# A change to a kernel

A Trainium2 kernel in raw Bass. Each change is traced through the code before it is run; then its result is given, and at the end why.

## The kernel

This version passes the check below.

~~~python
from contextlib import ExitStack
import concourse.bass as bass
import concourse.mybir as mybir
import numpy as np
F32 = mybir.dt.float32
F32R = mybir.dt.float32r
I32 = mybir.dt.int32
ALU = mybir.AluOpType
ACT = mybir.ActivationFunctionType
F, D, P = 32, 64, 128
BATCH, BLK = 2048, 512
NBLK = BATCH // BLK
TB = BLK // P
DUO = 2 * D
NPAIR = F * (F - 1) // 2
NM = F // 2
GROUPS = list(range(F - 2, -1, -1))
DUOS = [(i, m) for i in GROUPS for m in sorted(range((i + 1) // 2, NM), reverse=i == 0)]
NDUO = len(DUOS)
NUNIT = NDUO // 2
NQUAD = NDUO // 4
QCH = 16
NCH = NQUAD // QCH
NGRP = len(GROUPS)
FIRST = {i: next(d for d, (g, _) in enumerate(DUOS) if g == i) for i in GROUPS}
LAST = {i: max(d for d, (g, _) in enumerate(DUOS) if g == i) for i in GROUPS}
LAST_UNIT = {m: max(d for d, (_, k) in enumerate(DUOS) if k == m) // 2 for m in range(NM)}
NROWS = 4
NWRAW = 2
NPROD = 4
NLEFT = 3
NTWICE = 3
LAG = 4
W_AHEAD = 3
W_PART = 4 * QCH
def pair_index(i, j):
    return i * F - i * (i + 1) // 2 + (j - i - 1)
def halves(d):
    i, m = DUOS[d]
    return [pair_index(i, j) if j > i else None for j in (2 * m, 2 * m + 1)]
EMPTY = [d for d in range(NDUO) if halves(d)[0] is None]
def quad_runs(n):
    runs = []
    for c, p in enumerate(h for d in range(4 * n, 4 * n + 4) for h in halves(d)):
        if p is None:
            continue
        if runs and runs[-1][0] + runs[-1][2] == c and runs[-1][1] + runs[-1][2] == p:
            runs[-1][2] += 1
        else:
            runs.append([c, p, 1])
    return [(c * D, p, k) for c, p, k in runs]
def quad_spans(n):
    spans = []
    for c, _, k in quad_runs(n):
        if spans and spans[-1][1] == c:
            spans[-1][1] = c + k * D
        else:
            spans.append([c, c + k * D])
    return spans
def z_row(d):
    return d // (4 * QCH), 32 * (d % 4) + 2 * (d // 4 % QCH)
def twice_slots():
    slots, place = {}, 0
    for i in GROUPS:
        slots[i] = place % NTWICE
        place += 2 if i in (8, 5) else 1
    return slots
SLOT = twice_slots()
def before_in_ring(slots, order, x):
    at = order.index(x)
    for k in range(at - 1, at - 1 - len(order), -1):
        if slots[order[k]] == slots[x]:
            return (0 if k >= 0 else -1), order[k]
def block_steps():
    before = {d: [] for d in range(NDUO)}
    at = 0
    for i in GROUPS[2:]:
        _, user = before_in_ring(SLOT, GROUPS, i)
        free = FIRST[min(i + 2, F - 2)] if user != i + 2 else FIRST[i + 1]
        if i % 2 == 1:
            at_lo = min(at + 4, FIRST[i])
            before[at_lo].append(("lo", i // 2, 0))
            free = max(free, min(at_lo + 4, FIRST[i]))
        at = max(at, free)
        before[at].append(("f", i, 0))
        if i % 2 == 0 and i > 0:
            before[at].append(("x", i // 2 - 1, 0))
    for at, kind, v in ((4, "x", NM - 1), (6, "lo", NM - 1), (8, "f", F - 2), (8, "x", NM - 2),
                        (11, "lo", NM - 2), (13, "f", F - 3)):
        before[FIRST[0] + at].append((kind, v, 1))
    steps = []
    for d in range(NDUO):
        steps += before[d] + [("left", d, 0)]
        n, rest = divmod(d - 3 - LAG, 4)
        if rest == 0:
            steps.append(("sum", n % NQUAD, 0 if n >= 0 else -1))
    return steps
PROLOGUE = [("x", NM - 1, 0), ("lo", NM - 1, 0), ("f", F - 2, 0),
            ("x", NM - 2, 0), ("lo", NM - 2, 0), ("f", F - 3, 0)]
STEPS = block_steps()
def steps_of(first, last):
    steps = [s for s in STEPS if not (first and s[2] < 0) and not (last and s[2] > 0)]
    if last:
        steps += [(kind, v, 0) for kind, v, o in STEPS if o < 0]
    return (PROLOGUE if first else []) + steps
F_COUNT = {i: F - 1 - i for i in GROUPS}
X_COUNT = {m: NM - m for m in range(NM)}
def wait(engine, semaphore, value):
    if not isinstance(value, int) or value > 0:
        engine.wait_ge(semaphore, value)
def over_blocks(engine, body):
    body(0, True, False)
    with engine.Fori(1, NBLK - 1) as b:
        body(b, False, False)
    body(NBLK - 1, False, True)
def build(nc, t):
    H1, H2 = t["W_top2"].shape
    ND = t["dense_ctx"].shape[1]
    K1, K2 = H1 // P, H2 // P
    tables = [t[f"tbl_{f}"] for f in range(F)]
    w_top1 = t["W_top1"]
    z_dram = nc.dram_tensor("z_dram", (NBLK, P, NCH, BLK), F32, kind="Internal").ap()
    w1_dram = nc.dram_tensor("w1_dram", (P, NCH, H1), F32, kind="Internal").ap()
    with ExitStack() as ctx:
        sb = lambda name, shape, dt=F32: ctx.enter_context(nc.sbuf_tensor(name, shape, dt))
        ps = lambda name, shape: ctx.enter_context(nc.psum_tensor(name, shape, F32))
        sem = lambda name: ctx.enter_context(nc.semaphore(name))
        ident = sb("ident", [P, P])
        pick = sb("pick", [P, 64])
        w_raw = sb("w_raw", [P, NWRAW, 4 * DUO])
        xT = sb("xT", [P, NM, BLK])
        x_parts = sb("x_parts", [P, 2, BLK], F32R)
        x_twice = sb("x_twice", [P, NTWICE, 2, BLK], F32R)
        rows = sb("rows", [P, NROWS, TB, 2, D])
        prod = sb("prod", [P, NPROD, 2, BLK])
        z_out = sb("z_out", [P, BLK])
        ids_now = sb("ids_now", [P, TB, F], I32)
        with nc.sbuf_tensor("w_split_a", [P, W_PART, DUO], F32R) as w_a, \
                nc.sbuf_tensor("w_split_b", [P, NDUO - W_PART, DUO], F32R) as w_b:
            pass
        w1 = sb("w1", [P, NCH, H1])
        w2 = sb("w2", [P, K1, H2])
        w1d = sb("w1d", [ND, H1])
        w3 = sb("w3", [P, K2])
        b1 = sb("b1", [P, K1])
        b2 = sb("b2", [P, K2])
        dense = sb("dense", [P, BATCH // P, ND])
        zT = [sb(f"zT{b}", [P, NCH, BLK]) for b in range(NBLK)]
        h1T = sb("h1T", [P, 2, K1, BLK])
        h2T = sb("h2T", [P, 2, K2, BLK])
        denseT = sb("denseT", [ND, BATCH])
        y_sb = sb("y_sb", [1, BATCH])
        N_TOP_IN = 7
        def w_cols(d, a, e):
            part, d = (w_a, d) if d < W_PART else (w_b, d - W_PART)
            return part[:, :, :].rearrange("p d c -> p (d c)")[:, DUO * d + a:DUO * d + e]
        left = ps("left", [P, 2 * NLEFT, BLK])
        z_ps = ps("z_ps", [P, BLK])
        x_ps = ps("x_ps", [P, BLK])
        h1_ps, h2_ps, y_ps, d_ps = left[:, 0:2, :], left[:, 2:4, :], left[0:1, 4, :], x_ps[0:ND, :]
        ids_loaded = sem("ids_loaded")
        const_set = sem("const_set")
        consts = sem("consts")
        w_zeroed = sem("w_zeroed")
        rows_loaded = [sem(f"rows_loaded{r}") for r in range(NROWS)]
        w_loaded = [sem(f"w_loaded{r}") for r in range(NWRAW)]
        w_hi = sem("w_hi")
        w_ready = sem("w_ready")
        pairs_begun = sem("pairs_begun")
        x_in_psum = sem("x_in_psum")
        x_ready = sem("x_ready")
        x_hi = sem("x_hi")
        x_lo = sem("x_lo")
        f_ready = sem("f_ready")
        left_done = sem("left_done")
        prod_ready = sem("prod_ready")
        sum_done = sem("sum_done")
        z_copied = sem("z_copied")
        z_stored = sem("z_stored")
        w1_moved = sem("w1_moved")
        top_in = sem("top_in")
        zT_in = [sem(f"zT_in{b}") for b in range(NBLK)]
        d_in_psum = sem("d_in_psum")
        d_ready = sem("d_ready")
        h1_in_psum = sem("h1_in_psum")
        h1_ready = sem("h1_ready")
        h2_in_psum = sem("h2_in_psum")
        h2_ready = sem("h2_ready")
        y_in_psum = sem("y_in_psum")
        y_ready = sem("y_ready")
        y_out = sem("y_out")
        block = ctx.enter_context(nc.Block())
        @block.sync
        def _(sp):
            def store_z(b, c):
                sp.wait_ge(z_copied, NCH * b + c + 1)
                sp.dma_start(z_dram[b, :, c, :], z_out[:, :]).then_inc(z_stored, 16)
            for n in range(NQUAD):
                if n >= NWRAW:
                    sp.wait_ge(w_ready, n - NWRAW + 1)
                for c, p, k in quad_runs(n):
                    for half in (0, D):
                        sp.dma_start(w_raw[half:half + D, n % NWRAW, c:c + k * D].rearrange("d (p e) -> d p e", e=D),
                                     t["L0_rec_W"][p:p + k, :, :].rearrange("p d e -> d p e")).then_inc(w_loaded[n % NWRAW], 16)
                if n % QCH == 8 and n > QCH:
                    store_z(0, n // QCH - 1)
            store_z(0, NCH - 1)
            sp.wait_ge(w_zeroed, 1)
            zeros = w_cols(EMPTY[0], 0, D)[0:8, :].bitcast(F32)
            for c in range(NCH):
                for d in range(4 * QCH * c, 4 * QCH * (c + 1)):
                    _, r = z_row(d)
                    lower, upper = halves(d)
                    if lower is None:
                        sp.dma_start(w1_dram[r, c, :].rearrange("(a n) -> a n", n=D), zeros).then_inc(w1_moved, 16)
                        sp.dma_start(w1_dram[r + 1:r + 2, c, :], w_top1[upper:upper + 1, :]).then_inc(w1_moved, 16)
                    else:
                        sp.dma_start(w1_dram[r:r + 2, c, :], w_top1[lower:lower + 2, :]).then_inc(w1_moved, 16)
                store_z(1, c)
            with sp.Fori(2, NBLK - 1) as b:
                for c in range(NCH):
                    store_z(b, c)
            store_z(NBLK - 1, 0)
            sp.wait_ge(left_done, NDUO * (NBLK - 1) + W_PART)
            sp.wait_ge(w1_moved, 16 * (NDUO + len(EMPTY)))
            sp.wait_ge(z_stored, 16 * NCH * (NBLK - 1))
            sp.dma_start(w1[:, :, :], w1_dram[:, :, :]).then_inc(top_in, 16)
            sp.dma_start(w2[:, :, :], t["W_top2"].rearrange("(k p) n -> p k n", p=P)).then_inc(top_in, 16)
            sp.dma_start(w1d[:, :], w_top1[NPAIR:NPAIR + ND, :]).then_inc(top_in, 16)
            sp.dma_start(dense[:, :, :], t["dense_ctx"].rearrange("(t p) k -> p t k", p=P)).then_inc(top_in, 16)
            sp.dma_start(b1[:, :], t["b_top1"].rearrange("(k p) -> p k", p=P), allow_slow_non_contiguous=True).then_inc(top_in, 16)
            sp.dma_start(b2[:, :], t["b_top2"].rearrange("(k p) -> p k", p=P), allow_slow_non_contiguous=True).then_inc(top_in, 16)
            sp.dma_start(w3[:, :], t["W_top3"].rearrange("(k p) o -> p (k o)", p=P), allow_slow_non_contiguous=True).then_inc(top_in, 16)
            for b in range(2):
                sp.dma_start(zT[b][:, :, :], z_dram[b, :, :, :]).then_inc(zT_in[b], 16)
            for c in range(1, NCH - 1):
                store_z(NBLK - 1, c)
            sp.wait_ge(left_done, NDUO * NBLK)
            for b in range(2, NBLK - 1):
                sp.dma_start(zT[b][:, :, :], z_dram[b, :, :, :]).then_inc(zT_in[b], 16)
            store_z(NBLK - 1, NCH - 1)
            sp.wait_ge(z_stored, 16 * NCH * NBLK)
            sp.dma_start(zT[NBLK - 1][:, :, :], z_dram[NBLK - 1, :, :, :]).then_inc(zT_in[NBLK - 1], 16)
            sp.wait_ge(y_ready, NBLK)
            sp.dma_start(t["y"].rearrange("b o -> o b"), y_sb[:, :]).then_inc(y_out, 16)
            sp.wait_ge(y_out, 16)
        @block.gpsimd
        def _(pool):
            nc.gpsimd.memset(ident[:, :], 0.0).then_inc(const_set, 1)
            nc.gpsimd.memset(pick[:, :], 0.0).then_inc(const_set, 1)
            pool.wait_ge(const_set, 2)
            nc.gpsimd.affine_select(out=ident[:, :], in_=ident[:, :], compare_op=ALU.not_equal, fill=1.0,
                                    base=0, pattern=[[-1, P]], channel_multiplier=1).then_inc(consts, 1)
            pool.wait_ge(consts, 1)
            nc.gpsimd.memset(pick[0:D, 30:31], 1.0).then_inc(consts, 1)
            pool.wait_ge(consts, 2)
            nc.gpsimd.memset(pick[D:P, 31:32], 1.0).then_inc(consts, 1)
            ids = t["ids"].rearrange("(t p) f -> p t f", p=P)
            def body(b):
                for r in range(NROWS):
                    wait(pool, rows_loaded[r], 16 * 2 * TB * (NM // NROWS) * b)
                pool.dma_start(ids_now[:, :, :], ids[:, bass.ds(b * TB, TB), :]).then_inc(ids_loaded, 16)
                pool.wait_ge(ids_loaded, 16 * b + 16)
                for s in range(NM):
                    m = NM - 1 - s
                    r = s % NROWS
                    wait(pool, x_in_psum, NM * b + s - NROWS + 1)
                    pool.sem_inc(pairs_begun, 1)
                    for f in (2 * m + 1, 2 * m):
                        for k in range(TB):
                            pool.indirect_dma_start(
                                rows[:, r, k, f % 2, :], None, tables[f],
                                bass.IndirectOffsetOnAxis(ap=ids_now[:, k, f:f + 1], axis=0),
                            ).then_inc(rows_loaded[r], 16)
            body(0)
            with pool.Fori(1, NBLK) as b:
                body(b)
        @block.scalar
        def _(act):
            def split_w(n):
                loads = sum(2 * len(quad_runs(k)) for k in range(n % NWRAW, n + 1, NWRAW))
                act.wait_ge(w_loaded[n % NWRAW], 16 * loads)
                for a, e in quad_spans(n):
                    last = nc.scalar.activation(w_cols(4 * n, a, e), w_raw[:, n % NWRAW, a:e], ACT.Copy)
                last.then_inc(w_hi, 1)
            def body(b0, first, final):
                w_next = 0
                for kind, v, o in steps_of(first, final):
                    b = b0 + o
                    if first and kind == "left" and v % 4 == 0:
                        while w_next < min(NQUAD, v // 4 + W_AHEAD):
                            split_w(w_next)
                            w_next += 1
                    if kind == "x":
                        wait(act, x_in_psum, NM * b + X_COUNT[v])
                        wait(act, prod_ready, NUNIT * b - NUNIT + LAST_UNIT[v] + 1)
                        nc.scalar.activation(xT[:, v, :], x_ps[:, :], ACT.Copy).then_inc(x_ready, 1)
                        wait(act, f_ready, NGRP * b + F_COUNT.get(2 * v + 2, 0))
                        nc.scalar.activation(x_parts[:, 0, :], x_ps[:, :], ACT.Copy).then_inc(x_hi, 1)
                    if kind == "f":
                        wait(act, x_lo, NM * b + X_COUNT[v // 2])
                        ob, user = before_in_ring(SLOT, GROUPS, v)
                        wait(act, left_done, NDUO * (b + ob) + LAST[user] + 1)
                        parts = x_parts[D * (v % 2):D * (v % 2) + D, :, :]
                        nc.scalar.activation(x_twice[0:D, SLOT[v], :, :], parts, ACT.Copy)
                        nc.scalar.activation(x_twice[D:P, SLOT[v], :, :], parts, ACT.Copy).then_inc(f_ready, 1)
                    if kind == "sum" and v % QCH == QCH - 1:
                        c = v // QCH
                        wait(act, sum_done, NQUAD * b + v + 1)
                        wait(act, z_stored, 16 * (NCH * b + c))
                        nc.scalar.activation(z_out[:, :], z_ps[:, :], ACT.Copy).then_inc(z_copied, 1)
            over_blocks(act, body)
            for b in range(NBLK):
                act.wait_ge(d_in_psum, b + 1)
                nc.scalar.activation(denseT[:, b * BLK:(b + 1) * BLK], d_ps, ACT.Copy).then_inc(d_ready, 1)
            act.wait_ge(top_in, 16 * N_TOP_IN)
            for b in range(NBLK):
                for q in range(K1):
                    act.wait_ge(h1_in_psum, K1 * b + q + 1)
                    if b >= 2:
                        act.wait_ge(h2_in_psum, K2 * (b - 1))
                    nc.scalar.activation(h1T[:, b % 2, q, :], h1_ps[:, (K1 * b + q) % 2, :], ACT.Relu,
                                         bias=b1[:, q:q + 1]).then_inc(h1_ready, 1)
                for q in range(K2):
                    act.wait_ge(h2_in_psum, K2 * b + q + 1)
                    if b >= 2:
                        act.wait_ge(y_in_psum, b - 1)
                    nc.scalar.activation(h2T[:, b % 2, q, :], h2_ps[:, (K2 * b + q) % 2, :], ACT.Relu,
                                         bias=b2[:, q:q + 1]).then_inc(h2_ready, 1)
                act.wait_ge(y_in_psum, b + 1)
                nc.scalar.activation(y_sb[:, b * BLK:(b + 1) * BLK], y_ps, ACT.Copy).then_inc(y_ready, 1)
        @block.vector
        def _(dve):
            for d in EMPTY:
                last = nc.vector.memset(w_cols(d, 0, D).bitcast(F32), 0.0)
            last.then_inc(w_zeroed, 1)
            def split_w(n):
                dve.wait_ge(w_hi, n + 1)
                for a, e in quad_spans(n):
                    cols = w_cols(4 * n, a, e)[D:P, :]
                    last = nc.vector.tensor_tensor(cols, w_raw[D:P, n % NWRAW, a:e], cols, ALU.subtract)
                last.then_inc(w_ready, 1)
            def body(b0, first, final):
                w_next = 0
                for kind, v, o in steps_of(first, final):
                    b = b0 + o
                    if first and kind == "left" and v % 4 == 0:
                        while w_next < min(NQUAD, v // 4 + W_AHEAD):
                            split_w(w_next)
                            w_next += 1
                    if kind == "lo":
                        wait(dve, x_hi, NM * b + X_COUNT[v])
                        nc.vector.tensor_tensor(x_parts[:, 1, :], x_ps[:, :], x_parts[:, 0, :],
                                                ALU.subtract).then_inc(x_lo, 1)
                    if kind == "left" and v % 2 == 1:
                        u = v // 2
                        m0, m1 = DUOS[v - 1][1], DUOS[v][1]
                        wait(dve, left_done, NDUO * b + v + 1)
                        wait(dve, x_ready, NM * b + X_COUNT[min(m0, m1)])
                        wait(dve, sum_done, NQUAD * b + (u - NPROD) // 2 + 1)
                        if m0 == m1:
                            other = xT[:, m0:m0 + 1, :].to_broadcast([P, 2, BLK])
                        else:
                            step = m1 - m0
                            other = xT[:, m0:m1 + 1:step, :] if step > 0 else xT[:, m0:m1 - 1 if m1 else None:step, :]
                        nc.vector.tensor_tensor(prod[:, u % NPROD, :, :], left[:, 2 * (u % NLEFT):2 * (u % NLEFT) + 2, :],
                                                other, ALU.mult).then_inc(prod_ready, 1)
            over_blocks(dve, body)
        @block.tensor
        def _(pe):
            pe.wait_ge(consts, 3)
            def body(b0, first, final):
                for kind, v, o in steps_of(first, final):
                    b = b0 + o
                    if kind == "x":
                        s = NM - 1 - v
                        wait(pe, rows_loaded[s % NROWS], 16 * 2 * TB * (NM // NROWS * b + s // NROWS + 1))
                        wait(pe, x_ready, NM * b + X_COUNT[v] - 1)
                        wait(pe, x_lo, NM * b + X_COUNT[v] - 1)
                        for k in range(TB):
                            both = rows[:, s % NROWS, k, :, :].rearrange("p f d -> p (f d)")
                            last = nc.tensor.transpose(x_ps[:, k * P:(k + 1) * P], both, ident[:, :])
                        last.then_inc(x_in_psum, 1)
                    if kind == "left":
                        i, u = DUOS[v][0], v // 2
                        if v == FIRST[i]:
                            wait(pe, f_ready, NGRP * b + F_COUNT[i])
                        if first and v % 4 == 0:
                            pe.wait_ge(w_ready, v // 4 + 1)
                        if v % 2 == 0:
                            ob, user = before_in_ring([k % NLEFT for k in range(NUNIT)], list(range(NUNIT)), u)
                            wait(pe, prod_ready, NUNIT * (b + ob) + user + 1)
                        place = 2 * (u % NLEFT) + v % 2
                        for part in range(2):
                            last = nc.tensor.matmul(left[:, place, :], w_cols(v, 0, DUO),
                                                    x_twice[:, SLOT[i], part, :], start=part == 0, stop=part == 1)
                        last.then_inc(left_done, 1)
                    if kind == "sum":
                        wait(pe, prod_ready, NUNIT * b + 2 * v + 2)
                        k = v % QCH
                        if k == 0:
                            wait(pe, z_copied, NCH * b + v // QCH)
                        for q in range(4):
                            last = nc.tensor.matmul(z_ps[32 * q:32 * q + 32, :], pick[:, 30 - 2 * k:62 - 2 * k],
                                                    prod[:, (2 * v + q // 2) % NPROD, q % 2, :],
                                                    start=k == 0, stop=k == QCH - 1)
                        last.then_inc(sum_done, 1)
            over_blocks(pe, body)
            pe.wait_ge(top_in, 16 * N_TOP_IN)
            for b in range(NBLK):
                if b:
                    pe.wait_ge(d_ready, b)
                for k in range(TB):
                    last = nc.tensor.transpose(d_ps[:, k * P:(k + 1) * P], dense[:, TB * b + k, :], ident[:, :])
                last.then_inc(d_in_psum, 1)
            pe.wait_ge(d_ready, NBLK)
            for b in range(NBLK):
                pe.wait_ge(zT_in[b], 16)
                for q in range(K1):
                    n = K1 * b + q
                    if n >= 2:
                        pe.wait_ge(h1_ready, n - 1)
                    for c in range(NCH):
                        nc.tensor.matmul(h1_ps[:, n % 2, :], w1[:, c, q * P:(q + 1) * P], zT[b][:, c, :],
                                         start=c == 0, stop=False)
                    nc.tensor.matmul(h1_ps[:, n % 2, :], w1d[:, q * P:(q + 1) * P], denseT[:, b * BLK:(b + 1) * BLK],
                                     start=False, stop=True).then_inc(h1_in_psum, 1)
                pe.wait_ge(h1_ready, K1 * (b + 1))
                for q in range(K2):
                    n = K2 * b + q
                    if n >= 2:
                        pe.wait_ge(h2_ready, n - 1)
                    for c in range(K1):
                        last = nc.tensor.matmul(h2_ps[:, n % 2, :], w2[:, c, q * P:(q + 1) * P], h1T[:, b % 2, c, :],
                                                start=c == 0, stop=c == K1 - 1)
                    last.then_inc(h2_in_psum, 1)
                pe.wait_ge(h2_ready, K2 * (b + 1))
                if b:
                    pe.wait_ge(y_ready, b)
                for c in range(K2):
                    last = nc.tensor.matmul(y_ps, w3[:, c:c + 1], h2T[:, b % 2, c, :], start=c == 0, stop=c == K2 - 1)
                last.then_inc(y_in_psum, 1)
def kernel(**inputs):
    import concourse.bacc as bacc
    from concourse.bass_utils import run_bass_kernel_spmd
    nc = bacc.Bacc("TRN2", target_bir_lowering=False, num_devices=1)
    arrays, tensors = {}, {}
    for name, value in inputs.items():
        a = np.ascontiguousarray(value)
        arrays[f"in_{name}"] = a
        tensors[name] = nc.dram_tensor(f"in_{name}", a.shape, mybir.dt.from_np(a.dtype), kind="ExternalInput").ap()
    tensors["y"] = nc.dram_tensor("out_y", (BATCH, 1), F32, kind="ExternalOutput").ap()
    build(nc, tensors)
    result = run_bass_kernel_spmd(nc, [arrays], core_ids=[0])
    return result.results[0]["out_y"]
~~~

## The check

Each version is built for the chip and then run in the instruction-level simulator with its race detector on. The run must end, and the outputs must be finite and agree with the reference within bounds. A version can fail by a data race, a semaphore race, a deadlock, NaN or inf, wrong values, a read of memory that it has not written, or a refusal by the build. The simulator fills memory that was never written with NaN and refuses most reads of bytes that still belong to an earlier tile.

## Change 1, to the kernel above

~~~diff
--- before.py
+++ after.py
@@ -32,16 +32,19 @@
 NTWICE = 3
 LAG = 4
 W_AHEAD = 3
-W_PART = 4 * QCH
+W_PART = 3 * 4 * QCH
+W_VECTOR = 32
+F_VECTOR = 22
 def pair_index(i, j):
     return i * F - i * (i + 1) // 2 + (j - i - 1)
 def halves(d):
     i, m = DUOS[d]
     return [pair_index(i, j) if j > i else None for j in (2 * m, 2 * m + 1)]
 EMPTY = [d for d in range(NDUO) if halves(d)[0] is None]
-def quad_runs(n):
+def loads(n):
+    order = sorted(range(4 * n, 4 * n + 4), key=lambda d: DUOS[d][1]) if DUOS[4 * n][0] == 0 else range(4 * n, 4 * n + 4)
     runs = []
-    for c, p in enumerate(h for d in range(4 * n, 4 * n + 4) for h in halves(d)):
+    for c, p in enumerate(h for d in order for h in halves(d)):
         if p is None:
             continue
         if runs and runs[-1][0] + runs[-1][2] == c and runs[-1][1] + runs[-1][2] == p:
@@ -49,13 +52,16 @@
         else:
             runs.append([c, p, 1])
     return [(c * D, p, k) for c, p, k in runs]
-def quad_spans(n):
+def pieces(n):
+    if DUOS[4 * n][0] == 0:
+        return [(DUO * k + D * (halves(4 * n + k)[0] is None), DUO * (3 - k) + D * (halves(4 * n + k)[0] is None),
+                 DUO - D * (halves(4 * n + k)[0] is None)) for k in range(4)]
     spans = []
-    for c, _, k in quad_runs(n):
-        if spans and spans[-1][1] == c:
-            spans[-1][1] = c + k * D
+    for c, _, k in loads(n):
+        if spans and spans[-1][0] + spans[-1][2] == c:
+            spans[-1][2] += k * D
         else:
-            spans.append([c, c + k * D])
+            spans.append([c, c, k * D])
     return spans
 def z_row(d):
     return d // (4 * QCH), 32 * (d % 4) + 2 * (d // 4 % QCH)
@@ -103,8 +109,11 @@
     if last:
         steps += [(kind, v, 0) for kind, v, o in STEPS if o < 0]
     return (PROLOGUE if first else []) + steps
+F_UPPER = {m: max(0, min(F - 1 - F_VECTOR, F - 1 - (2 * m + 2))) for m in range(NM)}
 F_COUNT = {i: F - 1 - i for i in GROUPS}
 X_COUNT = {m: NM - m for m in range(NM)}
+X_AT = {v: sum(k == "left" for k, _, _ in STEPS[:at]) for at, (kind, v, o) in enumerate(STEPS) if (kind, o) == ("x", 0)}
+TOP_STEPS = [(1, 0), (1, 1), (2, 0), (1, 2), (2, 1), (3, 0), (1, 3), (2, 2), (3, 1), (2, 3), (3, 2), (3, 3)]
 def wait(engine, semaphore, value):
     if not isinstance(value, int) or value > 0:
         engine.wait_ge(semaphore, value)
@@ -121,6 +130,8 @@
     w_top1 = t["W_top1"]
     z_dram = nc.dram_tensor("z_dram", (NBLK, P, NCH, BLK), F32, kind="Internal").ap()
     w1_dram = nc.dram_tensor("w1_dram", (P, NCH, H1), F32, kind="Internal").ap()
+    dense_dram = nc.dram_tensor("dense_dram", (ND, NBLK, BLK), F32, kind="Internal").ap()
+    assert ND == len(EMPTY)
     with ExitStack() as ctx:
         sb = lambda name, shape, dt=F32: ctx.enter_context(nc.sbuf_tensor(name, shape, dt))
         ps = lambda name, shape: ctx.enter_context(nc.psum_tensor(name, shape, F32))
@@ -140,24 +151,24 @@
             pass
         w1 = sb("w1", [P, NCH, H1])
         w2 = sb("w2", [P, K1, H2])
-        w1d = sb("w1d", [ND, H1])
         w3 = sb("w3", [P, K2])
         b1 = sb("b1", [P, K1])
         b2 = sb("b2", [P, K2])
-        dense = sb("dense", [P, BATCH // P, ND])
-        zT = [sb(f"zT{b}", [P, NCH, BLK]) for b in range(NBLK)]
+        zT = sb("zT", [P, NBLK, NCH, BLK])
         h1T = sb("h1T", [P, 2, K1, BLK])
         h2T = sb("h2T", [P, 2, K2, BLK])
-        denseT = sb("denseT", [ND, BATCH])
         y_sb = sb("y_sb", [1, BATCH])
-        N_TOP_IN = 7
+        N_TOP_IN = 5
         def w_cols(d, a, e):
             part, d = (w_a, d) if d < W_PART else (w_b, d - W_PART)
             return part[:, :, :].rearrange("p d c -> p (d c)")[:, DUO * d + a:DUO * d + e]
         left = ps("left", [P, 2 * NLEFT, BLK])
         z_ps = ps("z_ps", [P, BLK])
         x_ps = ps("x_ps", [P, BLK])
-        h1_ps, h2_ps, y_ps, d_ps = left[:, 0:2, :], left[:, 2:4, :], left[0:1, 4, :], x_ps[0:ND, :]
+        h1_ps, h2_ps, y_ps = left[:, 0:2, :], left[:, 2:4, :], left[0:1, 4, :]
+        dense = z_out[:, 0:BATCH // P * ND].rearrange("p (t k) -> p t k", k=ND)
+        dense_ps = left[0:ND, 0:NBLK, :]
+        denseT = prod[0:ND, 2:4, :, :].rearrange("k a b n -> k (a b) n")
         ids_loaded = sem("ids_loaded")
         const_set = sem("const_set")
         consts = sem("consts")
@@ -180,8 +191,12 @@
         w1_moved = sem("w1_moved")
         top_in = sem("top_in")
         zT_in = [sem(f"zT_in{b}") for b in range(NBLK)]
-        d_in_psum = sem("d_in_psum")
-        d_ready = sem("d_ready")
+        dense_in = sem("dense_in")
+        dense_in_psum = sem("dense_in_psum")
+        denseT_ready = sem("denseT_ready")
+        dense_stored = sem("dense_stored")
+        dense_rows_in = sem("dense_rows_in")
+        f_upper = sem("f_upper")
         h1_in_psum = sem("h1_in_psum")
         h1_ready = sem("h1_ready")
         h2_in_psum = sem("h2_in_psum")
@@ -195,24 +210,28 @@
             def store_z(b, c):
                 sp.wait_ge(z_copied, NCH * b + c + 1)
                 sp.dma_start(z_dram[b, :, c, :], z_out[:, :]).then_inc(z_stored, 16)
+            sp.dma_start(ids_now[:, :, :], t["ids"].rearrange("(t p) f -> p t f", p=P)[:, 0:TB, :]).then_inc(ids_loaded, 16)
+            sp.dma_start(dense[:, :, :], t["dense_ctx"].rearrange("(t p) k -> p t k", p=P)).then_inc(dense_in, 16)
             for n in range(NQUAD):
+                if n == NWRAW:
+                    sp.wait_ge(denseT_ready, 1)
+                    sp.dma_start(dense_dram[:, :, :], denseT).then_inc(dense_stored, 16)
                 if n >= NWRAW:
                     sp.wait_ge(w_ready, n - NWRAW + 1)
-                for c, p, k in quad_runs(n):
+                for c, p, k in loads(n):
                     for half in (0, D):
                         sp.dma_start(w_raw[half:half + D, n % NWRAW, c:c + k * D].rearrange("d (p e) -> d p e", e=D),
                                      t["L0_rec_W"][p:p + k, :, :].rearrange("p d e -> d p e")).then_inc(w_loaded[n % NWRAW], 16)
                 if n % QCH == 8 and n > QCH:
                     store_z(0, n // QCH - 1)
             store_z(0, NCH - 1)
-            sp.wait_ge(w_zeroed, 1)
-            zeros = w_cols(EMPTY[0], 0, D)[0:8, :].bitcast(F32)
             for c in range(NCH):
                 for d in range(4 * QCH * c, 4 * QCH * (c + 1)):
                     _, r = z_row(d)
                     lower, upper = halves(d)
                     if lower is None:
-                        sp.dma_start(w1_dram[r, c, :].rearrange("(a n) -> a n", n=D), zeros).then_inc(w1_moved, 16)
+                        k = NPAIR + EMPTY.index(d)
+                        sp.dma_start(w1_dram[r:r + 1, c, :], w_top1[k:k + 1, :]).then_inc(w1_moved, 16)
                         sp.dma_start(w1_dram[r + 1:r + 2, c, :], w_top1[upper:upper + 1, :]).then_inc(w1_moved, 16)
                     else:
                         sp.dma_start(w1_dram[r:r + 2, c, :], w_top1[lower:lower + 2, :]).then_inc(w1_moved, 16)
@@ -220,27 +239,31 @@
             with sp.Fori(2, NBLK - 1) as b:
                 for c in range(NCH):
                     store_z(b, c)
-            store_z(NBLK - 1, 0)
+            for c in range(NCH - 1):
+                store_z(NBLK - 1, c)
             sp.wait_ge(left_done, NDUO * (NBLK - 1) + W_PART)
             sp.wait_ge(w1_moved, 16 * (NDUO + len(EMPTY)))
             sp.wait_ge(z_stored, 16 * NCH * (NBLK - 1))
+            sp.wait_ge(dense_stored, 16)
             sp.dma_start(w1[:, :, :], w1_dram[:, :, :]).then_inc(top_in, 16)
+            for b in range(NBLK - 1):
+                sp.dma_start(zT[:, b, :, :], z_dram[b, :, :, :]).then_inc(zT_in[b], 16)
             sp.dma_start(w2[:, :, :], t["W_top2"].rearrange("(k p) n -> p k n", p=P)).then_inc(top_in, 16)
-            sp.dma_start(w1d[:, :], w_top1[NPAIR:NPAIR + ND, :]).then_inc(top_in, 16)
-            sp.dma_start(dense[:, :, :], t["dense_ctx"].rearrange("(t p) k -> p t k", p=P)).then_inc(top_in, 16)
             sp.dma_start(b1[:, :], t["b_top1"].rearrange("(k p) -> p k", p=P), allow_slow_non_contiguous=True).then_inc(top_in, 16)
             sp.dma_start(b2[:, :], t["b_top2"].rearrange("(k p) -> p k", p=P), allow_slow_non_contiguous=True).then_inc(top_in, 16)
             sp.dma_start(w3[:, :], t["W_top3"].rearrange("(k p) o -> p (k o)", p=P), allow_slow_non_contiguous=True).then_inc(top_in, 16)
-            for b in range(2):
-                sp.dma_start(zT[b][:, :, :], z_dram[b, :, :, :]).then_inc(zT_in[b], 16)
-            for c in range(1, NCH - 1):
-                store_z(NBLK - 1, c)
-            sp.wait_ge(left_done, NDUO * NBLK)
-            for b in range(2, NBLK - 1):
-                sp.dma_start(zT[b][:, :, :], z_dram[b, :, :, :]).then_inc(zT_in[b], 16)
+            def dense_rows(b, e):
+                for k, d in enumerate(EMPTY):
+                    c, r = z_row(d)
+                    sp.dma_start(zT[r:r + 1, b:e, c, :], dense_dram[k:k + 1, b:e, :]).then_inc(dense_rows_in, 16)
+            for b in range(NBLK - 1):
+                sp.wait_ge(zT_in[b], 16)
+            dense_rows(0, NBLK - 1)
             store_z(NBLK - 1, NCH - 1)
             sp.wait_ge(z_stored, 16 * NCH * NBLK)
-            sp.dma_start(zT[NBLK - 1][:, :, :], z_dram[NBLK - 1, :, :, :]).then_inc(zT_in[NBLK - 1], 16)
+            sp.dma_start(zT[:, NBLK - 1, :, :], z_dram[NBLK - 1, :, :, :]).then_inc(zT_in[NBLK - 1], 16)
+            sp.wait_ge(zT_in[NBLK - 1], 16)
+            dense_rows(NBLK - 1, NBLK)
             sp.wait_ge(y_ready, NBLK)
             sp.dma_start(t["y"].rearrange("b o -> o b"), y_sb[:, :]).then_inc(y_out, 16)
             sp.wait_ge(y_out, 16)
@@ -256,14 +279,27 @@
             pool.wait_ge(consts, 2)
             nc.gpsimd.memset(pick[D:P, 31:32], 1.0).then_inc(consts, 1)
             ids = t["ids"].rearrange("(t p) f -> p t f", p=P)
-            def body(b):
-                for r in range(NROWS):
-                    wait(pool, rows_loaded[r], 16 * 2 * TB * (NM // NROWS) * b)
-                pool.dma_start(ids_now[:, :, :], ids[:, bass.ds(b * TB, TB), :]).then_inc(ids_loaded, 16)
+            def split_w(n):
+                pool.wait_ge(w_ready, n)
+                pool.wait_ge(w_hi, n + 1)
+                for to, at, k in pieces(n):
+                    cols = w_cols(4 * n, to, to + k)[D:P, :]
+                    last = nc.gpsimd.tensor_tensor(cols, w_raw[D:P, n % NWRAW, at:at + k], cols, ALU.subtract)
+                last.then_inc(w_ready, 1)
+            def body(b, first):
+                w_next = W_VECTOR
+                if not first:
+                    for r in range(NROWS):
+                        pool.wait_ge(rows_loaded[r], 16 * 2 * TB * (NM // NROWS) * b)
+                    pool.dma_start(ids_now[:, :, :], ids[:, bass.ds(b * TB, TB), :]).then_inc(ids_loaded, 16)
                 pool.wait_ge(ids_loaded, 16 * b + 16)
                 for s in range(NM):
                     m = NM - 1 - s
                     r = s % NROWS
+                    if first and s >= NROWS:
+                        while w_next < (X_AT.get(m + NROWS, 0) - 1) // 4 + W_AHEAD:
+                            split_w(w_next)
+                            w_next += 1
                     wait(pool, x_in_psum, NM * b + s - NROWS + 1)
                     pool.sem_inc(pairs_begun, 1)
                     for f in (2 * m + 1, 2 * m):
@@ -272,16 +308,19 @@
                                 rows[:, r, k, f % 2, :], None, tables[f],
                                 bass.IndirectOffsetOnAxis(ap=ids_now[:, k, f:f + 1], axis=0),
                             ).then_inc(rows_loaded[r], 16)
-            body(0)
+                while first and w_next < NQUAD:
+                    split_w(w_next)
+                    w_next += 1
+            body(0, True)
             with pool.Fori(1, NBLK) as b:
-                body(b)
+                body(b, False)
         @block.scalar
         def _(act):
             def split_w(n):
-                loads = sum(2 * len(quad_runs(k)) for k in range(n % NWRAW, n + 1, NWRAW))
-                act.wait_ge(w_loaded[n % NWRAW], 16 * loads)
-                for a, e in quad_spans(n):
-                    last = nc.scalar.activation(w_cols(4 * n, a, e), w_raw[:, n % NWRAW, a:e], ACT.Copy)
+                count = sum(2 * len(loads(k)) for k in range(n % NWRAW, n + 1, NWRAW))
+                act.wait_ge(w_loaded[n % NWRAW], 16 * count)
+                for to, at, k in pieces(n):
+                    last = nc.scalar.activation(w_cols(4 * n, to, to + k), w_raw[:, n % NWRAW, at:at + k], ACT.Copy)
                 last.then_inc(w_hi, 1)
             def body(b0, first, final):
                 w_next = 0
@@ -296,39 +335,44 @@
                         wait(act, prod_ready, NUNIT * b - NUNIT + LAST_UNIT[v] + 1)
                         nc.scalar.activation(xT[:, v, :], x_ps[:, :], ACT.Copy).then_inc(x_ready, 1)
                         wait(act, f_ready, NGRP * b + F_COUNT.get(2 * v + 2, 0))
+                        wait(act, f_upper, (F - 1 - F_VECTOR) * b + F_UPPER[v])
                         nc.scalar.activation(x_parts[:, 0, :], x_ps[:, :], ACT.Copy).then_inc(x_hi, 1)
                     if kind == "f":
                         wait(act, x_lo, NM * b + X_COUNT[v // 2])
                         ob, user = before_in_ring(SLOT, GROUPS, v)
                         wait(act, left_done, NDUO * (b + ob) + LAST[user] + 1)
                         parts = x_parts[D * (v % 2):D * (v % 2) + D, :, :]
-                        nc.scalar.activation(x_twice[0:D, SLOT[v], :, :], parts, ACT.Copy)
-                        nc.scalar.activation(x_twice[D:P, SLOT[v], :, :], parts, ACT.Copy).then_inc(f_ready, 1)
+                        last = nc.scalar.activation(x_twice[0:D, SLOT[v], :, :], parts, ACT.Copy)
+                        if v < F_VECTOR:
+                            last = nc.scalar.activation(x_twice[D:P, SLOT[v], :, :], parts, ACT.Copy)
+                        last.then_inc(f_ready, 1)
                     if kind == "sum" and v % QCH == QCH - 1:
                         c = v // QCH
                         wait(act, sum_done, NQUAD * b + v + 1)
                         wait(act, z_stored, 16 * (NCH * b + c))
                         nc.scalar.activation(z_out[:, :], z_ps[:, :], ACT.Copy).then_inc(z_copied, 1)
+            act.wait_ge(dense_in_psum, 1)
+            nc.scalar.activation(denseT, dense_ps, ACT.Copy).then_inc(denseT_ready, 1)
             over_blocks(act, body)
-            for b in range(NBLK):
-                act.wait_ge(d_in_psum, b + 1)
-                nc.scalar.activation(denseT[:, b * BLK:(b + 1) * BLK], d_ps, ACT.Copy).then_inc(d_ready, 1)
             act.wait_ge(top_in, 16 * N_TOP_IN)
-            for b in range(NBLK):
-                for q in range(K1):
-                    act.wait_ge(h1_in_psum, K1 * b + q + 1)
-                    if b >= 2:
-                        act.wait_ge(h2_in_psum, K2 * (b - 1))
-                    nc.scalar.activation(h1T[:, b % 2, q, :], h1_ps[:, (K1 * b + q) % 2, :], ACT.Relu,
-                                         bias=b1[:, q:q + 1]).then_inc(h1_ready, 1)
-                for q in range(K2):
-                    act.wait_ge(h2_in_psum, K2 * b + q + 1)
-                    if b >= 2:
-                        act.wait_ge(y_in_psum, b - 1)
-                    nc.scalar.activation(h2T[:, b % 2, q, :], h2_ps[:, (K2 * b + q) % 2, :], ACT.Relu,
-                                         bias=b2[:, q:q + 1]).then_inc(h2_ready, 1)
-                act.wait_ge(y_in_psum, b + 1)
-                nc.scalar.activation(y_sb[:, b * BLK:(b + 1) * BLK], y_ps, ACT.Copy).then_inc(y_ready, 1)
+            for layer, b in TOP_STEPS:
+                if layer == 1:
+                    for q in range(K1):
+                        act.wait_ge(h1_in_psum, K1 * b + q + 1)
+                        if b >= 2:
+                            act.wait_ge(h2_in_psum, K2 * (b - 1))
+                        nc.scalar.activation(h1T[:, b % 2, q, :], h1_ps[:, (K1 * b + q) % 2, :], ACT.Relu,
+                                             bias=b1[:, q:q + 1]).then_inc(h1_ready, 1)
+                if layer == 2:
+                    for q in range(K2):
+                        act.wait_ge(h2_in_psum, K2 * b + q + 1)
+                        if b >= 2:
+                            act.wait_ge(y_in_psum, b - 1)
+                        nc.scalar.activation(h2T[:, b % 2, q, :], h2_ps[:, (K2 * b + q) % 2, :], ACT.Relu,
+                                             bias=b2[:, q:q + 1]).then_inc(h2_ready, 1)
+                if layer == 3:
+                    act.wait_ge(y_in_psum, b + 1)
+                    nc.scalar.activation(y_sb[:, b * BLK:(b + 1) * BLK], y_ps, ACT.Copy).then_inc(y_ready, 1)
         @block.vector
         def _(dve):
             for d in EMPTY:
@@ -336,20 +380,28 @@
             last.then_inc(w_zeroed, 1)
             def split_w(n):
                 dve.wait_ge(w_hi, n + 1)
-                for a, e in quad_spans(n):
-                    cols = w_cols(4 * n, a, e)[D:P, :]
-                    last = nc.vector.tensor_tensor(cols, w_raw[D:P, n % NWRAW, a:e], cols, ALU.subtract)
+                for to, at, k in pieces(n):
+                    cols = w_cols(4 * n, to, to + k)[D:P, :]
+                    last = nc.vector.tensor_tensor(cols, w_raw[D:P, n % NWRAW, at:at + k], cols, ALU.subtract)
                 last.then_inc(w_ready, 1)
             def body(b0, first, final):
                 w_next = 0
                 for kind, v, o in steps_of(first, final):
                     b = b0 + o
                     if first and kind == "left" and v % 4 == 0:
-                        while w_next < min(NQUAD, v // 4 + W_AHEAD):
+                        while w_next < min(W_VECTOR, v // 4 + W_AHEAD):
                             split_w(w_next)
                             w_next += 1
+                    if kind == "f" and v >= F_VECTOR:
+                        wait(dve, x_hi, NM * b + X_COUNT[v // 2])
+                        wait(dve, x_lo, NM * b + X_COUNT[v // 2])
+                        ob, user = before_in_ring(SLOT, GROUPS, v)
+                        wait(dve, left_done, NDUO * (b + ob) + LAST[user] + 1)
+                        nc.vector.tensor_copy(x_twice[D:P, SLOT[v], :, :],
+                                              x_parts[D * (v % 2):D * (v % 2) + D, :, :]).then_inc(f_upper, 1)
                     if kind == "lo":
                         wait(dve, x_hi, NM * b + X_COUNT[v])
+                        wait(dve, f_upper, (F - 1 - F_VECTOR) * b + F_UPPER[v])
                         nc.vector.tensor_tensor(x_parts[:, 1, :], x_ps[:, :], x_parts[:, 0, :],
                                                 ALU.subtract).then_inc(x_lo, 1)
                     if kind == "left" and v % 2 == 1:
@@ -357,6 +409,8 @@
                         m0, m1 = DUOS[v - 1][1], DUOS[v][1]
                         wait(dve, left_done, NDUO * b + v + 1)
                         wait(dve, x_ready, NM * b + X_COUNT[min(m0, m1)])
+                        if first and u == 2:
+                            dve.wait_ge(dense_stored, 16)
                         wait(dve, sum_done, NQUAD * b + (u - NPROD) // 2 + 1)
                         if m0 == m1:
                             other = xT[:, m0:m0 + 1, :].to_broadcast([P, 2, BLK])
@@ -385,6 +439,8 @@
                         i, u = DUOS[v][0], v // 2
                         if v == FIRST[i]:
                             wait(pe, f_ready, NGRP * b + F_COUNT[i])
+                            if i >= F_VECTOR:
+                                wait(pe, f_upper, (F - 1 - F_VECTOR) * b + F_COUNT[i])
                         if first and v % 4 == 0:
                             pe.wait_ge(w_ready, v // 4 + 1)
                         if v % 2 == 0:
@@ -405,41 +461,41 @@
                                                     prod[:, (2 * v + q // 2) % NPROD, q % 2, :],
                                                     start=k == 0, stop=k == QCH - 1)
                         last.then_inc(sum_done, 1)
+            pe.wait_ge(dense_in, 16)
+            for k in range(BATCH // P):
+                last = nc.tensor.transpose(dense_ps[:, k // TB, k % TB * P:(k % TB + 1) * P], dense[:, k, :], ident[:, :])
+            last.then_inc(dense_in_psum, 1)
+            pe.wait_ge(denseT_ready, 1)
             over_blocks(pe, body)
             pe.wait_ge(top_in, 16 * N_TOP_IN)
-            for b in range(NBLK):
-                if b:
-                    pe.wait_ge(d_ready, b)
-                for k in range(TB):
-                    last = nc.tensor.transpose(d_ps[:, k * P:(k + 1) * P], dense[:, TB * b + k, :], ident[:, :])
-                last.then_inc(d_in_psum, 1)
-            pe.wait_ge(d_ready, NBLK)
-            for b in range(NBLK):
-                pe.wait_ge(zT_in[b], 16)
-                for q in range(K1):
-                    n = K1 * b + q
-                    if n >= 2:
-                        pe.wait_ge(h1_ready, n - 1)
-                    for c in range(NCH):
-                        nc.tensor.matmul(h1_ps[:, n % 2, :], w1[:, c, q * P:(q + 1) * P], zT[b][:, c, :],
-                                         start=c == 0, stop=False)
-                    nc.tensor.matmul(h1_ps[:, n % 2, :], w1d[:, q * P:(q + 1) * P], denseT[:, b * BLK:(b + 1) * BLK],
-                                     start=False, stop=True).then_inc(h1_in_psum, 1)
-                pe.wait_ge(h1_ready, K1 * (b + 1))
-                for q in range(K2):
-                    n = K2 * b + q
-                    if n >= 2:
-                        pe.wait_ge(h2_ready, n - 1)
-                    for c in range(K1):
-                        last = nc.tensor.matmul(h2_ps[:, n % 2, :], w2[:, c, q * P:(q + 1) * P], h1T[:, b % 2, c, :],
-                                                start=c == 0, stop=c == K1 - 1)
-                    last.then_inc(h2_in_psum, 1)
-                pe.wait_ge(h2_ready, K2 * (b + 1))
-                if b:
-                    pe.wait_ge(y_ready, b)
-                for c in range(K2):
-                    last = nc.tensor.matmul(y_ps, w3[:, c:c + 1], h2T[:, b % 2, c, :], start=c == 0, stop=c == K2 - 1)
-                last.then_inc(y_in_psum, 1)
+            for layer, b in TOP_STEPS:
+                if layer == 1:
+                    pe.wait_ge(dense_rows_in, 16 * ND * (2 if b == NBLK - 1 else 1))
+                    for q in range(K1):
+                        n = K1 * b + q
+                        if n >= 2:
+                            pe.wait_ge(h1_ready, n - 1)
+                        for c in range(NCH):
+                            last = nc.tensor.matmul(h1_ps[:, n % 2, :], w1[:, c, q * P:(q + 1) * P], zT[:, b, c, :],
+                                                    start=c == 0, stop=c == NCH - 1)
+                        last.then_inc(h1_in_psum, 1)
+                if layer == 2:
+                    pe.wait_ge(h1_ready, K1 * (b + 1))
+                    for q in range(K2):
+                        n = K2 * b + q
+                        if n >= 2:
+                            pe.wait_ge(h2_ready, n - 1)
+                        for c in range(K1):
+                            last = nc.tensor.matmul(h2_ps[:, n % 2, :], w2[:, c, q * P:(q + 1) * P], h1T[:, b % 2, c, :],
+                                                    start=c == 0, stop=c == K1 - 1)
+                        last.then_inc(h2_in_psum, 1)
+                if layer == 3:
+                    pe.wait_ge(h2_ready, K2 * (b + 1))
+                    if b:
+                        pe.wait_ge(y_ready, b)
+                    for c in range(K2):
+                        last = nc.tensor.matmul(y_ps, w3[:, c:c + 1], h2T[:, b % 2, c, :], start=c == 0, stop=c == K2 - 1)
+                    last.then_inc(y_in_psum, 1)
 def kernel(**inputs):
     import concourse.bacc as bacc
     from concourse.bass_utils import run_bass_kernel_spmd
~~~

### Trace

1. Hunks in order.
- Constants: `W_PART` 64 to 192, `W_VECTOR = 32`, `F_VECTOR = 22`; `loads`/`pieces` replace `quad_runs`/`quad_spans` (columns of `w_raw`, `w_cols`).
- `F_UPPER`, `X_AT` and `TOP_STEPS` are new.
- `dense_dram` is added; `dense` becomes a view of `z_out`, `denseT` of `prod` slots 2-3, `dense_ps` of `left` banks 0-3; `zT` becomes one tensor; `w1d` goes.
- Semaphores: `dense_*` and `f_upper` in, `d_*` out.
- SP: first ids load, dense load and store, dense weight rows in place of zeros, dense rows into `zT`, later stores reordered.
- Pool: `split_w` for quads 32-63.
- ACT: the upper `x_twice` copy only for v < 22; dense copy; top layers by `TOP_STEPS`.
- DVE: quads 0-31 only, upper copies for v >= 22, a wait on `dense_stored`.
- PE: dense transposes first, `f_upper` waits, top layers reordered.

2. Sizes. Group i has 16 - (i+1)//2 duos, so NDUO = 16 + 2*(15+...+1) = 256, NQUAD = 64, FIRST[0] = 240. EMPTY holds the even i, 16 duos, so the assert wants ND = 16. ND is not printed; `zeros[0:8]` over 64 columns implies H1 = 512. `w_a` is 192*128*4 = 98304 bytes. The overlay is w1 8 KiB, zT 32, h1T 16, y_sb 8, plus w2 and h2T of modest size, so it sits inside `w_a`; SP waits `left_done` 256*3+192 before loading. Closed for ordinary H2.

3. `loads`/`pieces` for quads 60-63 (i = 0, m descending). Sorted by m, duo k of the quad lands at raw position 3-k. `pieces` reads `DUO * (3 - k)` and writes `DUO * k`. Quad 63, k=3 is m=0: its lower half is None, so 64 columns go from 64 to 448. This closes.

4. Dense path. Is `prod` reused too soon? DVE writes slot 2 first at u=2, behind `dve.wait_ge(dense_stored, 16)`; that store follows `sp.wait_ge(denseT_ready, 1)`. `left` is overwritten by PE only after `pe.wait_ge(denseT_ready, 1)`. `z_out` is rewritten by ACT only after it waited `dense_in_psum`. The ACT copy reads four banks with 2048 elements, under the 4K PSUM free-dimension limit of the Trainium skill's page "ScalarE: Activation LUTs". No cycle: SP issues quads 0 and 1 first, and PE needs only `consts` and `dense_in`.

5. `f_upper`. Nine groups, 30 down to 22, gives 9 per block. `F_UPPER[14]` = 31-30 = 1, matching the one f step (30) that reads x 15; `F_UPPER[15]` = 0. ACT waits it before overwriting part 0, DVE before part 1. The upper copy waits `x_hi`, `x_lo` and `left_done` of the slot's last user. PE waits `f_upper` as well as `f_ready`. Closed.

6. `w_ready` with two producers. DVE gives 1 to 32; Pool's `pool.wait_ge(w_ready, n)` at n=32 follows all of those, and later ones follow Pool's own. A value has one order. The operands are SBUF on partitions 64-127 only, so Pool's lack of a PSUM port does not matter.

7. When does Pool split within its gather loop? `while w_next < (X_AT.get(m + NROWS, 0) - 1) // 4 + W_AHEAD` starts from w_next = 32. The last trip is s=15, m=0, v=4. x 4 belongs to i=10, placed no later than FIRST[10] = 2*(1+...+10) = 110, so the bound is at most 109//4+3 = 30. At s=4 the value is (0-1)//4+3 = 2. The loop therefore never splits, and all 32 quads fall to `while first and w_next < NQUAD` after block 0's gathers. Those gathers need only `x_in_psum` 12, before left 110, which DVE's quads cover. No problem up to here.

8. Middle trip. Pool n=32 waits `w_hi` 33. ACT gives it at left 120 (30+3 = 33), and SP loaded quad 32 after `w_ready` 31. SP's quad 33 waits `w_ready` 32, quad 34 waits 33 from Pool. SP's stops in `store_z` at n=24, 40, 56 wait for ACT sums at left 67, 131, 195, which need quads up to about 18, 35, 51. These progress.

9. Last trip. Pool must finish n=63 before `with pool.Fori(1, NBLK)` starts, so before any block-1 gather. n=63 executes `pool.wait_ge(w_hi, 64)`. Which ACT step gives the 64th `w_hi`? The loop is `while w_next < min(NQUAD, v // 4 + W_AHEAD)` at left steps with v%4 == 0. At v=240: min(64, 63) = 63, so quads up to 62. At v=244: 64, so quad 63.

10. What stands on ACT between left 240 and left 244? `block_steps` puts `(4, "x", NM - 1)` into `before[FIRST[0] + 4]`, which is `before[244]`, with o=1; `steps += before[d] + [("left", d, 0)]` places it ahead of left 244. Block 0 has first=True and last=False, so `steps_of` keeps it. ACT there runs `wait(act, x_in_psum, NM * b + X_COUNT[v])` with b=1, v=15: 17.

11. Who supplies 17? Block 0 yields 16 increments. The 17th is PE's x step for block 1, behind `rows_loaded[0]` >= 16*2*4*(4*1+0+1) = 640. Block 0's gathers into slot 0 give 4 trips of 8 gathers of 16, which is 512. The rest comes from Pool's block-1 trip s=0, after `split_w(63)`.

12. Can another path break this? `w_hi` is incremented only in ACT's `split_w`; DVE splits only below 32; the ids and the gathers of block 1 are issued only by Pool after body(0). So Pool waits for ACT's `w_hi` 64, ACT for PE's `x_in_psum` 17, PE for `rows_loaded[0]` 640, and that for Pool. The circle is closed on every schedule. In the version before, Pool had no split work, so its first gathers for block 1 did not depend on ACT's `w_hi` 64.

13. The top-layer hunks lie after this point. Dense rows overwrite zT rows only after `zT_in` waits, and `dense_rows_in` is waited in full batches of 16*ND. `h1T[:, b % 2]` and `h2T` reuse keep their waits on `h2_in_psum` and `y_in_psum`. Nothing there is met before step 12.

14. Weighing: steps 2 to 8 leave no race, unwritten read or illegal operand ahead of left 244 in block 0. The cycle of steps 9 to 12 is certain and comes within block 0. The forecast is that the run stops without finishing: a deadlock among Pool, ACT and PE.

Verdict before the run: it deadlocks (chance of passing: 3 in 100).

### Result

The version failed with a data race.

~~~text
RaceCondition: Serialization hazard (Pool instruction with Q7 core 4 reading SBUF partitions 64-79 then Pool instruction with Q7 core 0 reading SBUF partitions 64-79): the earlier instruction completes at semaphore $107 >= 512 and engine Pool has only waited for $107 >= 384 when the current instruction issues; two Q7 cores both reading, or both writing, the same 16 SBUF partitions at the same time can corrupt data and hang the Pool engine (seen on trn2 hardware). Make the Pool engine wait for the earlier instruction's completion before it issues the current one.
Earlier instruction:
I-1066 :  PL DMACopy out=[dt.float32@rows_set+1920:[[2048, 128], [1, 64]]] in=[dt.float32@in_tbl_0_set:[[64, 1250], [1, 64]], dt.int32@ids_now_set+96:[[128, 128], [1, 1]], R[Pool_last_index_1064]] queue=qPoolDynamic mode=Copy oob_is_err=True cce_op=AluOpType.bypass single_packet=False ant_dge_precooked=False  update:S[rows_loaded3]+=16
Current instruction:
I-1069 :  PL TensorTensor wait:S[w_hi]>=33 out=[dt.float32r@w_split_a_set+1589248:[[24576, 64], [1, 512]]] in=[dt.float32@w_raw_set+65536:[[1024, 64], [1, 512]], dt.float32r@w_split_a_set+1589248:[[24576, 64], [1, 512]]] op=AluOpType.subtract  update:S[w_ready]++1
~~~

## Trying a fix

The message pairs the last gather of block 0 (`rows_loaded3`, reaching 16*2*4*4 = 512) with Pool's new `split_w(32)` (`w_hi` >= 33). Core 4 reads `ids_now` partitions 64-79; the subtraction starts at 64, so core 0 reads them. Only trip s=11, count 384, is known complete. Pool needs all four `rows_loaded` counts before the tail splits and `w_ready` 64 before block 1's gathers. The in-loop splits never run. Steps 9 to 12 also hold: `W_AHEAD = 4` makes ACT issue quad 63's split at left 240, before x at 244. Step 13 misses another slip: the second `dense_rows` can raise `dense_rows_in` while PE's wait for 16*ND still lacks first-batch increments. SP must wait for the first batch.

~~~diff
--- before.py
+++ after.py
@@ -32,5 +32,5 @@
 NTWICE = 3
 LAG = 4
-W_AHEAD = 3
+W_AHEAD = 4
 W_PART = 3 * 4 * QCH
 W_VECTOR = 32
@@ -264,4 +264,5 @@
             sp.dma_start(zT[:, NBLK - 1, :, :], z_dram[NBLK - 1, :, :, :]).then_inc(zT_in[NBLK - 1], 16)
             sp.wait_ge(zT_in[NBLK - 1], 16)
+            sp.wait_ge(dense_rows_in, 16 * ND)
             dense_rows(NBLK - 1, NBLK)
             sp.wait_ge(y_ready, NBLK)
@@ -309,7 +310,12 @@
                                 bass.IndirectOffsetOnAxis(ap=ids_now[:, k, f:f + 1], axis=0),
                             ).then_inc(rows_loaded[r], 16)
+                if first:
+                    for r in range(NROWS):
+                        pool.wait_ge(rows_loaded[r], 16 * 2 * TB * (NM // NROWS))
                 while first and w_next < NQUAD:
                     split_w(w_next)
                     w_next += 1
+                if first:
+                    pool.wait_ge(w_ready, NQUAD)
             body(0, True)
             with pool.Fori(1, NBLK) as b:
~~~

The gathers finish without any split, so the four new waits close no circle, and each core handover between gathers and subtractions is now ordered. At left 240 the bound is 60+4 = 64; quad 63's load needs only `w_ready` 62, so Pool can reach block 1. SP's stops at n=24, 40 and 56 keep their supply. The remaining risk is a hidden fault in the reordered top layers or in a Pool subtraction; passing is likelier than not. Chance of passing: 77 in 100.

The patched version stopped with an error in the simulator.

~~~text
RuntimeError: Attempt to update semaphore #100 ids_loaded in software dma but it must start at 0 and instead its value is 16
~~~

### A second try, on top of the first

The first try's fault is gone, and another that it hid now shows. The run reached Pool's block-1 load of `ids_now`, which is issued only after `split_w(63)`, so both the core handover and the circle through `w_hi` 64 are passed. The change moved block 0's load to SP, whose `then_inc(ids_loaded, 16)` leaves `ids_loaded` at 16. Pool's first `ids_loaded` increment is then a software DMA on a semaphore that must start at 0; the message gives exactly that value 16. SP's load needs a semaphore of its own, which keeps the early load. Pool waits for it in block 0; in block b from 1 on, Pool has issued b loads itself, so its count becomes 16*b. The `rows_loaded` semaphores have only Pool gathers and need no change.

~~~diff
--- before.py
+++ after.py
@@ -171,4 +171,5 @@
         denseT = prod[0:ND, 2:4, :, :].rearrange("k a b n -> k (a b) n")
         ids_loaded = sem("ids_loaded")
+        ids_first = sem("ids_first")
         const_set = sem("const_set")
         consts = sem("consts")
@@ -211,5 +212,5 @@
                 sp.wait_ge(z_copied, NCH * b + c + 1)
                 sp.dma_start(z_dram[b, :, c, :], z_out[:, :]).then_inc(z_stored, 16)
-            sp.dma_start(ids_now[:, :, :], t["ids"].rearrange("(t p) f -> p t f", p=P)[:, 0:TB, :]).then_inc(ids_loaded, 16)
+            sp.dma_start(ids_now[:, :, :], t["ids"].rearrange("(t p) f -> p t f", p=P)[:, 0:TB, :]).then_inc(ids_first, 16)
             sp.dma_start(dense[:, :, :], t["dense_ctx"].rearrange("(t p) k -> p t k", p=P)).then_inc(dense_in, 16)
             for n in range(NQUAD):
@@ -294,5 +295,8 @@
                         pool.wait_ge(rows_loaded[r], 16 * 2 * TB * (NM // NROWS) * b)
                     pool.dma_start(ids_now[:, :, :], ids[:, bass.ds(b * TB, TB), :]).then_inc(ids_loaded, 16)
-                pool.wait_ge(ids_loaded, 16 * b + 16)
+                if first:
+                    pool.wait_ge(ids_first, 16)
+                else:
+                    pool.wait_ge(ids_loaded, 16 * b)
                 for s in range(NM):
                     m = NM - 1 - s
~~~

`ids_loaded` now starts at 0 for Pool's loads of blocks 1 to 3 and reaches 16, 32 and 48, the values waited for; block 0 waits for all 16 of `ids_first`. One more semaphore fits in the 256 on the core, of which some are reserved. The overwrite of `ids_now` still follows the four `rows_loaded` waits. What remains untested is blocks 1 to 3 and the reordered top layers with the dense rows, where a hidden fault could still show. Chance of passing: 80 in 100.

The patched version passed the check.

The pass confirms that both handovers between gathers and subtractions are now ordered and that `ids_first` leaves Pool's `ids_loaded` at zero; the patched version was not run on a chip. `W_AHEAD = 4` and SP's wait on `dense_rows_in` had no run alone, so neither is proven. The patch cures the reported fault and keeps Pool's 32 quads. It gives up overlap of the gathers with Pool's splits. The in-loop `split_w` never runs, but would need the same waits if its bound grew.

## Why change 1 failed

The rule comes from the message: two Q7 cores must not both read, or both write, the same 16 SBUF partitions at once. Cores are counted from an operand's start partition, and a queue's program order is no wait. In the kernel before change 1, the same gathers had no Pool compute after them. A chip is exposed too: the message cites trn2 hardware.

The fault in block 1 has its own rule, given by the second message: a semaphore raised by a software DMA must start at zero. The Trainium skill's page "DMA: Bandwidth & Descriptors" likewise asks for a dedicated semaphore that is 0 at first DMA use. Before the change, Pool alone raised this one.

The trace in hindsight. Step 6 closed Pool's new `tensor_tensor` with "partitions 64-127 only", checking semaphores and PSUM but not which Q7 cores read those partitions beside the gathers. Step 7 had even placed the first split right after the gathers; asking which wait covers `rows_loaded[3]` 512 would have shown the gap. Step 7's "No problem up to here" and step 14's "no race" ahead of left 244 are therefore false.

The cycle of steps 9 to 12 recounts correctly, but it lies later than the reported fault. No run showed it: the first try widened `W_AHEAD` in the same patch that cured the race.

Step 1 lists SP's "first ids load", and no later step asks which kinds of DMA then raise `ids_loaded`. That question finds the fault that the second run showed in block 1.

Step 13 is also wrong to rest on full batches of `dense_rows_in`. Both batches share one semaphore and SP did not wait for the first before issuing the second, so PE's wait for 16*ND could be met by a mixture. This was not run either; the patched version makes SP wait in between.

To carry over. When a change puts a Pool compute instruction before or after indirect gathers, count the Q7 cores from each operand's start partition. Where two different cores would both read, or both write, the same 16 partitions, look for a Pool wait that covers the completion of the earlier instruction before the later one issues. When it moves a DMA to another engine, check which other DMAs raise the same semaphore, and whether a software DMA still finds it at zero.
